# A change to a kernel

A Trainium2 kernel in Tile. Each change is traced through the code before it is run; then its result is given, and at the end why.

## The inputs

From the reference program:

~~~python
kernel_name = 'mk_prb_d2_jaxref_r4_18b752'
~~~

The reference program's inputs, by name, type and shape:

~~~text
L0_attn_x: float32 [8, 512, 256]
L0_attn_W_DKV: float32 [256, 64]
L0_attn_W_UK: float32 [64, 256]
L0_attn_W_UV: float32 [64, 256]
L0_attn_W_UQ: float32 [256, 256]
L0_attn_W_O: float32 [256, 256]
L0_ffn_w1_w: float32 [1024, 256]
L0_ffn_w1_s: float32 [1024]
L0_ffn_w2_w: float32 [1024, 256]
L0_ffn_w2_s: float32 [1024]
L0_ffn_h1_w: float32 [1024, 1024]
L0_ffn_h1_s: float32 [1024]
L0_ffn_h2_w: float32 [1024, 1024]
L0_ffn_h2_s: float32 [1024]
L0_ffn_w3_w: float32 [256, 1024]
L0_ffn_w3_s: float32 [256]
L1_attn_Wqkv: float32 [768, 256]
L1_attn_Wout: float32 [256, 256]
L1_attn_Wpos: float32 [16, 4]
L1_attn_coeffs: float32 [4, 101]
L1_ffn_controller: float32 [256, 16, 4]
L1_ffn_f1: float32 [256, 16, 4, 64]
L1_ffn_f2: float32 [16, 4, 64, 256]
L1_ffn_bias: float32 [16, 4, 64]
~~~

## The kernel

This version passes the check below. Parts that the changes do not touch are left out, as marked.

~~~python
from collections import deque
from contextlib import ExitStack
import numpy as np
import concourse.bass as bass
import concourse.tile as tile
from concourse import mybir
from concourse._compat import with_exitstack
from concourse.masks import make_identity
F32 = mybir.dt.float32
F32R = mybir.dt.float32r
I32 = mybir.dt.int32
BF16 = mybir.dt.bfloat16
AF = mybir.ActivationFunctionType
ALU = mybir.AluOpType
AX = mybir.AxisListType
PSUM = bass.MemoryType.PSUM
DRAM = bass.MemoryType.DRAM
P = 128
B, S, D = 8, 512, 256
NT = B * S // P
TPB = S // P
H, HD = 16, 16
LAT = 64
HID = 1024
NO = HID // P
NTAP, NFILT, RES = 101, 4, 128
ES, ESZ, NE = 64, 64, 16
SKEW = 896
BIG = 1e30
EPS = 1e-5
C_GM = 0
C_TIE = 8
C_REV = 24
C_CAUSAL = 152
C_AFTER = 664
C_ALL = 792
def shape_constants():
    p = np.arange(P)
    c = np.zeros((P, C_ALL), np.float32)
    c[:, C_GM : C_GM + 8] = (p // NE)[:, None] == np.arange(8)[None, :]
    c[:, C_TIE : C_TIE + NE] = np.float32(1e-6) * (np.arange(NE, dtype=np.float32) * np.float32(1.0 / (NE - 1)))
    c[:, C_REV : C_REV + P] = np.eye(P)[::-1]
    c[:, C_CAUSAL : C_CAUSAL + S] = np.where(np.arange(S)[None, :] - 384 > p[:, None], BIG, 0.0)
    c[:, C_AFTER : C_AFTER + P] = np.where(p[:, None] > p[None, :], BIG, 0.0)
    proto = np.arange(RES, dtype=np.float32) * np.float32(1.0 / (RES - 1))
    dist = np.abs(np.arange(2 * S - 1) - (S - 1)).astype(np.float32) / np.float32(S - 1)
    idx = np.clip(np.round(dist * np.float32(RES - 1)).astype(np.int32), 0, RES - 1)
    at = idx[None, :] - np.arange(NTAP)[:, None]
    ramp = np.zeros((NTAP, 2 * S), np.float32)
    ramp[:, : 2 * S - 1] = np.where(at >= 0, proto[np.maximum(at, 0)], 0.0)
    return c, ramp
@with_exitstack
def block_kernel(ctx: ExitStack, tc: tile.TileContext, a: dict, out: bass.AP):
    nc = tc.nc
    cpool = ctx.enter_context(tc.tile_pool(name="const", bufs=1))
    dram = ctx.enter_context(tc.tile_pool(name="dram", bufs=1, space=DRAM))
    turn = [0]
    def evacuate(dst, src):
        turn[0] ^= 1
        if turn[0]:
            nc.vector.tensor_copy(dst, src)
        else:
            nc.scalar.copy(dst, src)
    x = {}
    def fetch_x(pool, b, src):
        x[b] = pool.tile([P, TPB, D], F32, tag="x", name="x")
        nc.sync.dma_start(x[b], src[b * S : (b + 1) * S, :].rearrange("(t p) d -> p t d", p=P))
    def leave_x(b, dst):
        nc.sync.dma_start(dst[b * S : (b + 1) * S, :].rearrange("(t p) d -> p t d", p=P), x[b])
    x1d = dram.tile([B * S, D], F32, name="x1d")
    x2d = dram.tile([B * S, D], F32, name="x2d")
    xnd = dram.tile([B * P, 2 * S], F32, name="xnd")
    cst = cpool.tile([P, C_ALL], F32, name="cst")
    nc.scalar.dma_start(cst, a["cst"])
    ident = cpool.tile([P, P], F32, name="ident")
    make_identity(nc, ident)
    def load_k(pool, name, width, eng, k=D):
        t = pool.tile([P, k // P, width], F32, name=name)
        eng.dma_start(t, a[name].rearrange("(k p) n -> p k n", p=P))
        return t
    mv = cpool.tile([P, 2, NT, 2], F32, name="mv")
    rstd = cpool.tile([P, 2, NT], F32, name="rstd")
    def norm_stats(layer, b, pool):
        for _ in norm_steps(layer, b, pool):
            pass
    def norm_steps(layer, b, pool):
        for t in range(TPB):
            st = pool.tile([P, 6], F32, tag="bn", name="bn")
            nc.vector.bn_stats(st, x[b][:, t, :])
            nc.vector.bn_aggr(mv[:, layer, b * TPB + t, :], st)
        ve = pool.tile([P, TPB], F32, tag="ve", name="ve")
        nc.vector.tensor_scalar_add(ve, mv[:, layer, b * TPB : (b + 1) * TPB, 1], EPS)
        sd = pool.tile([P, TPB], F32, tag="sd", name="sd")
# ... lines 94 to 96 left out
        r0 = pool.tile([P, TPB], F32, tag="r0", name="r0")
        nc.vector.reciprocal(r0, sd)
        r2 = pool.tile([P, TPB], F32, tag="r2", name="r2")
# ... lines 100 to 103 left out
    def normalise(layer, b, t, dst):
        i = b * TPB + t
        nc.vector.tensor_scalar(
            dst, x[b][:, t, :], mv[:, layer, i, 0:1], rstd[:, layer, i : i + 1], ALU.subtract, ALU.mult
        )
    def transpose_tiles(srcs, dst, psum, tag):
        for _ in transpose_steps(srcs, dst, psum, tag, evacuate):
            pass
    def transpose_steps(srcs, dst, psum, tag, evacuate):
        for i in range(0, len(srcs), 2):
            ps = psum.tile([P, 2, 2, P], F32, tag=tag, name="xT_ps")
            for j in range(2):
                for d in range(2):
                    nc.tensor.transpose(ps[:, d, j, :], srcs[i + j][:, d * P : (d + 1) * P], ident)
            yield
            evacuate(
                dst[:, :, i * P : (i + 2) * P],
                ps.rearrange("p d j q -> p d (j q)"),
            )
            yield
    ROW_M = 96
    identb = cpool.tile([P, P], BF16, name="identb")
    nc.vector.tensor_copy(identb, ident)
    after = cpool.tile([P, P], BF16, name="after")
    nc.vector.tensor_copy(after, cst[:, C_AFTER : C_AFTER + P])
    def split(pool, ps, scale, dst):
        hi = pool.tile([P, S], F32R, tag="hi", name="hi")
        nc.scalar.activation(hi, ps, AF.Copy, scale=scale)
        lo = pool.tile([P, S], F32R, tag="lo", name="lo")
        nc.vector.scalar_tensor_tensor(lo, ps, scale, hi.bitcast(F32), ALU.mult, ALU.subtract)
        rows = dst.rearrange("(h l i) t -> l h i t", l=2, i=HD)
        for part, t in enumerate((hi, lo)):
            nc.sync.dma_start(rows[part], t.bitcast(F32))
    ORDERED = {mybir.EngineType.PE, mybir.EngineType.DVE, mybir.EngineType.Activation}
    class Attention:
        def __init__(self, st, causal, order, lag, stacks, bias_of, w_out, prep, done, cn_bufs):
            self.causal, self.order, self.lag, self.bias_of = causal, order, lag, bias_of
            self.w_out, self.prep, self.done = w_out, prep, done
            pool = lambda name, bufs, **k: st.enter_context(tc.tile_pool(name=name, bufs=bufs, **k))
            self.ps_s = pool("ps_s", 2, space=PSUM)
            self.ps_t = pool("ps_t", 3, space=PSUM)
            self.ps_c = pool("ps_c", 1, space=PSUM)
            self.ps_m = pool("ps_m", 2, space=PSUM)
            self.fixed = pool("stacks", 1)
            self.work = pool("aw", 2)
            self.pts = pool("pts", 10)
            self.prp = pool("prep", 2)
            self.cnp = pool("cn", cn_bufs)
            self.stacks = []
            for i in range(stacks):
                qs = self.fixed.tile([P, 4, S], F32R, name=f"qs{i}")
                ks = self.fixed.tile([P, 4, S], F32R, name=f"ks{i}")
                for t, v in ((qs, 0.0), (ks, -1.0)):
                    nc.gpsimd.memset(t[64:, :, :].bitcast(F32), 0.0)
                nc.gpsimd.memset(ks[ROW_M : ROW_M + 2, :, :].bitcast(F32), -1.0)
                self.stacks.append((qs, ks))
            self.vst = []
            for i in range(2 if causal else 1):
                v = self.fixed.tile([P, 4, TPB, 4, 2 * HD], F32, name=f"vst{i}")
                nc.gpsimd.memset(v, 1.0)
                self.vst.append(v)
            self.qd = {b: dram.tile([2 * D, S], F32, name=f"qd{int(causal)}{b}") for b in range(B)}
            self.kd = {b: dram.tile([2 * D, S], F32, name=f"kd{int(causal)}{b}") for b in range(B)}
            self.vd = {b: dram.tile([P, 4 * S], F32, name=f"vd{int(causal)}{b}") for b in range(B)}
            self.jobs = {}
            self.cn = {}
            self.tasks = deque()
        def keep_v(self, b, t, v_ps):
            nc.vector.tensor_copy(
                self.vst[b % len(self.vst)][:, :, t : t + 2, :, :HD].rearrange("p g j r e -> p j g r e"),
                v_ps.rearrange("p j (g r e) -> p j g r e", g=4, e=HD),
            )
        def leave_v(self, b):
            nc.sync.dma_start(self.vd[b], self.vst[b % len(self.vst)].rearrange("p g j r e -> p (g j r e)"))
        def load(self, t):
            if t >= len(self.order):
                return
            b, g = self.order[t]
            qs, ks = self.stacks[t % len(self.stacks)]
            rows = slice(g * 8 * HD, (g + 1) * 8 * HD)
            q = self.qd[b][rows, :].rearrange("(r p) t -> p r t", p=2 * HD)
            k = self.kd[b][rows, :].rearrange("(r p) t -> p r t", p=2 * HD)
            for i in range(2):
                nc.sync.dma_start(qs[32 * i : 32 * i + 32].bitcast(F32), q)
            nc.sync.dma_start(ks[0:32].bitcast(F32), k)
            nc.sync.dma_start(ks[32:48].bitcast(F32), k[16:32])
            nc.sync.dma_start(ks[48:64].bitcast(F32), k[0:16])
            v = self.work.tile([P, TPB, 4, 2 * HD], F32, tag="v", name="v", bufs=len(self.stacks))
            nc.sync.dma_start(v.rearrange("p j r e -> p (j r e)"), self.vd[b][:, g * S : (g + 1) * S])
            least = self.work.tile([P, TPB, 4], F32, tag="least", name="least", bufs=3)
            self.jobs[t] = {"qs": qs, "ks": ks, "v": v, "least": least, "p": {}}
        def first(self, s, r):
            t, c = divmod(s, 4)
            job = self.jobs[t]
            width = (c + 1) * P if self.causal else S
            n = max(width, 256)
            ps = self.ps_s.tile([P, S], F32, tag="s", name="s_ps")
            nc.tensor.matmul(
                ps[:, :n],
                lhsT=job["qs"][:ROW_M, r, c * P : (c + 1) * P],
                rhs=job["ks"][:ROW_M, r, :n],
                start=True,
                stop=True,
            )
            if self.causal:
                add = cst[:, C_CAUSAL + 384 - c * P : C_CAUSAL + S]
            else:
                add = self.bias_of(self.order[t][1], r, c)
            junk = self.work.tile([P, S], F32, tag="junk", name="junk")
            nc.vector.tensor_tensor_reduce(
                junk[:, :width], ps[:, :width], add, 1.0, 3e38, ALU.add, ALU.min, job["least"][:, c, r : r + 1]
            )
        def maxima(self, t):
            job = self.jobs[t]
            parts = self.work.tile([P, TPB, 2, 4], F32R, tag="parts", name="parts")
            nc.vector.tensor_copy(parts[:, :, 0, :], job["least"])
            nc.vector.tensor_tensor(parts[:, :, 1, :], job["least"], parts[:, :, 0, :].bitcast(F32), ALU.subtract)
            yield
            ps = self.ps_m.tile([8, S], F32, tag="m", name="m_ps")
            for c in range(TPB):
                nc.tensor.transpose(
                    ps[:, c * P : (c + 1) * P], parts[:, c].rearrange("p l r -> p (l r)").bitcast(F32), ident
                )
            yield True
            rows = self.work.tile([8, S], F32R, tag="rows", name="rows")
            nc.scalar.copy(rows, ps)
            for part in range(2):
                nc.sync.dma_start(
                    job["qs"][ROW_M + part : ROW_M + part + 1].bitcast(F32), rows[4 * part : 4 * part + 4, :].bitcast(F32)
                )
            yield
        def second(self, n, r):
            t, j = divmod(n, 4)
            job = self.jobs[t]
            lo = j * P if self.causal else 0
            base = min(lo, 256)
            ps = self.ps_t.tile([P, S], F32, tag="t", name="t_ps")
            nc.tensor.matmul(
                ps[:, base:],
                lhsT=job["ks"][:, r, j * P : (j + 1) * P],
                rhs=job["qs"][:, r, base:],
                start=True,
                stop=not self.causal,
            )
            pt = self.pts.tile([P, S], F32, tag="pt", name="pt")
            src = ps
            if self.causal:
                nc.tensor.matmul(ps[:, lo : lo + P], lhsT=identb, rhs=after, start=False, stop=True)
            else:
                nc.vector.tensor_tensor(pt, ps, self.bias_of(self.order[t][1], r, j), ALU.add)
                src = pt
            nc.scalar.activation(pt[:, lo:], src[:, lo:], AF.Exp, scale=-1.0)
            job["p"][j, r] = pt
        def weigh(self, n):
            t, j = divmod(n, 4)
            job = self.jobs[t]
            lo = j * P if self.causal else 0
            if j == 0:
                job["ctx"] = self.ps_c.tile([P, S], F32, tag="c", name="ctx_ps")
            for r in range(4):
                nc.tensor.matmul(
                    job["ctx"][32 * r : 32 * r + 32, lo:],
                    lhsT=job["v"][:, j, r, :],
                    rhs=job["p"].pop((j, r))[:, lo:],
                    start=(j == 0),
                    stop=(j == 3),
                )
        def finish(self, t):
            b, g = self.order[t]
            cx = self.work.tile([P, S], F32, tag="cx", name="cx")
            nc.scalar.copy(cx, self.jobs[t]["ctx"])
            del self.jobs[t]
            yield
            tp = self.ps_m.tile([P, TPB, P], F32, tag="m", name="tp_ps")
            for c in range(TPB):
                nc.tensor.transpose(tp[:, c, :], cx[:, c * P : (c + 1) * P], ident)
            yield True
            by_head = tp.rearrange("p c (r e) -> p c r e", e=2 * HD)
            inv = self.work.tile([P, TPB, 4], F32, tag="inv", name="inv")
            nc.vector.reciprocal(inv, by_head[:, :, :, HD])
            if b not in self.cn:
                self.cn[b] = self.cnp.tile([P, TPB, D], F32, tag="cn", name="cn")
            nc.vector.tensor_tensor(
                self.cn[b][:, :, g * 4 * HD : (g + 1) * 4 * HD].rearrange("p c (r e) -> p c r e", e=HD),
                by_head[:, :, :, :HD],
                inv.unsqueeze(3).to_broadcast([P, TPB, 4, HD]),
                ALU.mult,
            )
            yield
            if g < 3:
                return
            cn = self.cn.pop(b)
            cnT = self.work.tile([P, 2, S], F32, tag="cnT", name="cnT")
            for d in range(2):
                ps = self.ps_m.tile([P, S], F32, tag="m", name="ct_ps")
                for c in range(TPB):
                    nc.tensor.transpose(ps[:, c * P : (c + 1) * P], cn[:, c, d * P : (d + 1) * P], ident)
                yield True
                nc.scalar.copy(cnT[:, d, :], ps)
                yield
            for c in range(0, TPB, 2):
                ps = self.ps_m.tile([P, 2, D], F32, tag="m", name="o_ps")
                for i in range(2):
                    for d in range(2):
                        nc.tensor.matmul(
                            ps[:, i, :],
                            lhsT=cnT[:, d, (c + i) * P : (c + i + 1) * P],
                            rhs=self.w_out[:, d, :],
                            start=(d == 0),
                            stop=(d == 1),
                        )
                yield True
                nc.vector.tensor_add(x[b][:, c : c + 2, :], x[b][:, c : c + 2, :], ps)
                yield
            self.done(b)
        def run(self, extra):
            jobs = len(self.order)
            behind, urgent, held = deque(), deque(), [None]
            def advance(queue, n=1):
                for _ in range(n):
                    while queue:
                        try:
                            next(queue[0])
                            break
                        except StopIteration:
                            queue.popleft()
            def close():
                while held[0] or urgent or behind:
                    queue = held[0] or urgent or behind
                    try:
                        held[0] = queue if next(queue[0]) else None
                        return
                    except StopIteration:
                        queue.popleft()
                        held[0] = None
            for task in extra(-1):
                for _ in task:
                    pass
            self.load(0)
            for n in range(-self.lag, 4 * jobs + 1):
                s = n + self.lag
                if s < 4 * jobs and s % 4 == 0:
                    while self.tasks:
                        advance(self.tasks)
                    self.tasks.extend(extra(s // 4))
                if s < 4 * jobs and s % 4 == 2:
                    self.load(s // 4 + 1)
                for r in range(4):
                    if s < 4 * jobs:
                        self.first(s, r)
                    if 0 <= n < 4 * jobs:
                        self.second(n, r)
                    if r == 1 and 0 <= n - 1 < 4 * jobs:
                        self.weigh(n - 1)
                        if n % 4 == 0:
                            behind.append(self.finish(n // 4 - 1))
                    close()
                    advance(self.tasks)
                if s < 4 * jobs and s % 4 == 3:
                    urgent.append(self.maxima(s // 4))
            while behind or urgent:
                close()
    def project(pool, psum, tag, lhs_of, rhs_of, nk, n_chunks, keep):
        for m in range(n_chunks):
            ps = psum.tile([P, S], F32, tag=tag, name="proj_ps")
            for k in range(nk):
                nc.tensor.matmul(ps, lhsT=lhs_of(k, m), rhs=rhs_of(k), start=(k == 0), stop=(k == nk - 1))
            yield None
            keep(m, ps)
            yield None
    vbias = dram.tile([H, 2 * S], F32, name="vbias")
    with ExitStack() as layer0:
        wpool = layer0.enter_context(tc.tile_pool(name="ffw", bufs=1))
        scales = {}
        for name in ("s1", "s2", "sh1", "sh2"):
            scales[name] = wpool.tile([P, NO], F32, name=name)
            nc.gpsimd.dma_start(scales[name], a[name])
        s3 = wpool.tile([P, D], F32, name="s3")
        nc.gpsimd.dma_start(s3, a["s3"].partition_broadcast(P))
        ffw = (("w1T", D, HID), ("w2T", D, HID), ("h1T", HID, HID), ("h2T", HID, HID), ("w3T", HID, D))
        copied = {n: dram.tile([k, w], F32, name=f"{n}_c") for n, k, w in ffw}
        somed = dram.tile([P, 1], I32, name="somed")
        flag = wpool.tile([1, 1], I32, name="flag")
        def look_at_weights(pool):
            bits = pool.tile([P, HID], I32, name="bits")
            nc.vector.memset(bits, 0)
            for n, k, w in ffw:
                nc.gpsimd.dma_start(copied[n], a[n])
                rows = HID // w
                for r in range(0, k // P, rows):
                    st = pool.tile([P, rows, w], F32, tag="st", name="st", bufs=2)
                    nc.gpsimd.dma_start(st, a[n][r * P : (r + rows) * P, :].rearrange("(k p) n -> p k n", p=P))
                    yield
                    nc.vector.tensor_tensor(
                        bits, bits, st.rearrange("p k n -> p (k n)").bitcast(I32), ALU.bitwise_or
                    )
                    yield
            some = pool.tile([P, 1], I32, name="some")
            nc.vector.tensor_single_scalar(bits, bits, 4095, ALU.bitwise_and)
            nc.vector.tensor_reduce(some, bits, AX.X, ALU.max)
            nc.sync.dma_start(somed, some)
            row = pool.tile([1, P], I32, name="row")
            nc.sync.dma_start(row, somed.rearrange("p o -> o p"))
            nc.vector.tensor_reduce(flag, row, AX.X, ALU.max)
            yield
        with ExitStack() as st:
            qkvw = st.enter_context(tc.tile_pool(name="qkvw", bufs=1))
            wdkv = load_k(qkvw, "wdkv", LAT, nc.scalar)
            wuq = load_k(qkvw, "wuq", D, nc.scalar)
            wuk = qkvw.tile([LAT, D], F32, name="wuk")
            nc.scalar.dma_start(wuk, a["wuk"])
            wuv = qkvw.tile([LAT, D], F32, name="wuv")
            nc.scalar.dma_start(wuv, a["wuv"])
            wo = load_k(qkvw, "wo", D, nc.scalar)
            xpool = st.enter_context(tc.tile_pool(name="x0", bufs=4))
            sp = st.enter_context(tc.tile_pool(name="setup", bufs=1))
            looks = look_at_weights(sp)
            coef = sp.tile([NFILT, NTAP], F32, name="coef")
            nc.gpsimd.dma_start(coef, a["coeffs"])
            wpos = sp.tile([NFILT, H], F32, name="wpos")
            nc.gpsimd.dma_start(wpos, a["wposT"])
            def bias_by_distance():
                t_ps = att.ps_m.tile([NTAP, H], F32, tag="m", name="t_ps")
                nc.tensor.matmul(t_ps, lhsT=coef, rhs=wpos, start=True, stop=True)
                yield
                taps = sp.tile([NTAP, H], F32, name="taps")
                nc.vector.tensor_scalar_mul(taps, t_ps, -1.0)
                yield
                for i in range(2):
                    half = slice(i * S, (i + 1) * S)
                    ramp = sp.tile([NTAP, S], F32, tag="ramp", name="ramp")
                    nc.gpsimd.dma_start(ramp, a["ramp"][:, half])
                    vb_ps = att.ps_m.tile([H, S], F32, tag="m", name="vb_ps")
                    nc.tensor.matmul(vb_ps, lhsT=taps, rhs=ramp, start=True, stop=True)
                    yield
                    vb = sp.tile([H, S], F32, tag="vb", name="vb")
                    evacuate(vb, vb_ps)
                    nc.gpsimd.dma_start(vbias[:, half], vb)
                    yield
            def prep0(b):
                pool, psum = att.prp, att.ps_m
                fetch_x(xpool, b, a["x"])
                yield
                yield from norm_steps(0, b, pool)
                xn = [pool.tile([P, D], F32, tag="xn", name="xn", bufs=4) for _ in range(TPB)]
                for t in range(TPB):
                    normalise(0, b, t, xn[t])
                    if t % 2:
                        yield
                xnT = pool.tile([P, 2, S], F32, tag="xnT", name="xnT")
                for i in range(0, TPB, 2):
                    yield from transpose_steps(xn[i : i + 2], xnT[:, :, i * P : (i + 2) * P], psum, "m", evacuate)
                nc.sync.dma_start(xnd[b * P : (b + 1) * P, :], xnT.rearrange("p k n -> p (k n)"))
                c_ps = psum.tile([LAT, S], F32, tag="m", name="c_ps")
                for k in range(2):
                    nc.tensor.matmul(c_ps, lhsT=wdkv[:, k, :], rhs=xnT[:, k, :], start=(k == 0), stop=(k == 1))
                ckv = pool.tile([LAT, S], F32, tag="ckv", name="ckv")
                yield
                evacuate(ckv, c_ps)
                yield
                yield from project(
                    pool, psum, "m", lambda k, m: wuq[:, k, m * P : (m + 1) * P], lambda k: xnT[:, k, :], 2, 2,
                    lambda m, ps: split(pool, ps, -(HD**-0.5), att.qd[b][2 * m * P : 2 * (m + 1) * P, :]),
                )
                yield from project(
                    pool, psum, "m", lambda k, m: wuk[:, m * P : (m + 1) * P], lambda k: ckv, 1, 2,
                    lambda m, ps: split(pool, ps, 1.0, att.kd[b][2 * m * P : 2 * (m + 1) * P, :]),
                )
                for t in range(0, TPB, 2):
                    v_ps = psum.tile([P, 2, D], F32, tag="m", name="v_ps")
                    for j in range(2):
                        nc.tensor.matmul(
                            v_ps[:, j, :], lhsT=ckv[:, (t + j) * P : (t + j + 1) * P], rhs=wuv, start=True, stop=True
                        )
                    yield
                    att.keep_v(b, t, v_ps)
                    yield
                att.leave_v(b)
            def extra0(t):
                if t < 0:
                    return [prep0(0)]
                more = []
                if t % 4 == 0 and t // 4 + 1 < B:
                    more.append(prep0(t // 4 + 1))
                if t == 2:
                    more.append(bias_by_distance())
                if t % 4 in (2, 3):
                    more.append(next(looks, None) for _ in range(8))
                return more
            att = Attention(
                st, True, [(b, g) for b in range(B) for g in range(4)], 8, 4, None, wo, None, lambda b: leave_x(b, x1d), 2
            )
            with tc.manual_schedule(engines=ORDERED):
                att.run(extra0)
                for _ in looks:
                    pass
        def feed_forward(fast):
            WT = F32R if fast else F32
            with ExitStack() as st:
                wp = st.enter_context(tc.tile_pool(name="ffm", bufs=1))
                xin = st.enter_context(tc.tile_pool(name="ffx", bufs=2))
                hid = st.enter_context(tc.tile_pool(name="hid", bufs=2))
                tmp = st.enter_context(tc.tile_pool(name="fft", bufs=2))
                ps_f = st.enter_context(tc.tile_pool(name="ps_f", bufs=6, space=PSUM))
                ps_o = st.enter_context(tc.tile_pool(name="ps_o", bufs=2, space=PSUM))
                xT = {}
                def fetch(b):
                    xT[b] = xin.tile([P, 2, S], F32, tag="xT", name="xT")
                    nc.sync.dma_start(xT[b].rearrange("p k n -> p (k n)"), xnd[b * P : (b + 1) * P, :])
                    fetch_x(xin, b, x1d)
                fetch(0)
                ws = {}
                for n, k, w in ffw:
                    ws[n] = wp.tile([P, k // P, w], WT, name=f"{n}_m")
                    src = (copied[n] if fast else a[n]).rearrange("(k p) n -> p k n", p=P)
                    dst = ws[n].bitcast(F32) if fast else ws[n]
                    for q in range(0, k // P, 2):
                        nc.sync.dma_start(dst[:, q : q + 2, :], src[:, q : q + 2, :])
                def parts(t, k, value):
                    if not fast:
                        return
                    nc.vector.tensor_copy(t[0][:, k, :], value)
                    nc.vector.tensor_tensor(t[1][:, k, :], value, t[0][:, k, :].bitcast(F32), ALU.subtract)
                def hidden(n):
                    if fast:
                        return [hid.tile([P, n, S], F32R, tag=f"h{n}{i}", name=f"h{n}{i}") for i in range(2)]
                    return [hid.tile([P, n, S], F32, tag=f"h{n}", name=f"h{n}")]
                def product(ps, pairs):
                    for i, (l, r) in enumerate(pairs):
                        nc.tensor.matmul(ps, lhsT=l, rhs=r, start=(i == 0), stop=(i == len(pairs) - 1))
                for b in range(B):
# ... lines 535 to 543 left out
                    def place(t, o):
                        return tmp.tile([P, S], F32, tag="hf", name="hf") if fast else t[0][:, o, :]
                    for o in range(NO):
                        cols = slice(o * P, (o + 1) * P)
                        gate = ps_f.tile([P, S], F32, tag="f", name="gate")
                        product(gate, [(ws["w1T"][:, k, cols], p[:, k, :]) for k in range(2) for p in xs])
                        val = ps_f.tile([P, S], F32, tag="f", name="val")
                        product(val, [(ws["w2T"][:, k, cols], p[:, k, :]) for k in range(2) for p in xs])
                        sg = tmp.tile([P, S], F32, tag="sg", name="sg")
# ... lines 553 to 556 left out
                    for w, sc in (("h1T", "sh1"), ("h2T", "sh2")):
                        hb = hidden(NO)
                        for o in range(NO):
                            cols = slice(o * P, (o + 1) * P)
                            ps = ps_f.tile([P, S], F32, tag="f", name="hid_ps")
# ... lines 562 to 566 left out
                    for t in range(TPB):
                        rows = slice(t * P, (t + 1) * P)
                        ps = ps_o.tile([P, D], F32, tag="o", name="ffo")
                        product(ps, [(p[:, k, rows], ws["w3T"][:, k, :]) for k in range(NO) for p in ha])
                        y = tmp.tile([P, D], F32, tag="y", name="y")
# ... lines 572 to 580 left out
    x3d = dram.tile([B * S, D], F32, name="x3d")
    xn1d = dram.tile([B * S, D], F32, name="xn1d")
    with ExitStack() as st:
        lpool = st.enter_context(tc.tile_pool(name="l1", bufs=1))
        xpool = st.enter_context(tc.tile_pool(name="x1", bufs=2))
        bpool = st.enter_context(tc.tile_pool(name="bias", bufs=2))
        skp = st.enter_context(tc.tile_pool(name="skew", bufs=1))
# ... lines 588 to 590 left out
        def build_bias(g):
            bias[g] = []
            for r in range(4):
                h = 4 * g + r
                sk = skp.tile([P, SKEW], F32, tag="sk", name="sk")
                row = vbias[h : h + 1, 0:1]
                nc.sync.dma_start(sk, bass.AP(row.tensor, row.offset, [[1, P], [1, SKEW]]))
                t = bpool.tile([P, SKEW], F32, tag=f"bias{r}", name=f"bias{r}")
                bias[g].append(t)
                for i in range(2):
                    cols = slice(i * (SKEW // 2), (i + 1) * (SKEW // 2))
                    ps = att1.ps_m.tile([P, SKEW // 2], F32, tag="m", name="b_ps")
                    nc.tensor.matmul(ps, lhsT=cst[:, C_REV : C_REV + P], rhs=sk[:, cols], start=True, stop=True)
                    yield
                    nc.scalar.copy(t[:, cols], ps)
                    yield
        def prep1(b):
            pool, psum = att1.prp, att1.ps_m
            fetch_x(xpool, b, x2d)
            yield
            yield
            xn = pool.tile([P, TPB, D], F32, tag="xn", name="xn", bufs=1)
            for t in range(TPB):
                normalise(1, b, t, xn[:, t, :])
                if t % 2:
                    yield
            nc.sync.dma_start(xn1d[b * S : (b + 1) * S, :].rearrange("(t p) d -> p t d", p=P), xn)
            yield
            xt = pool.tile([P, 2, S], F32, tag="xt", name="xt", bufs=1)
            for i in range(0, TPB, 2):
                yield from transpose_steps(
                    [xn[:, i + j, :] for j in range(2)], xt[:, :, i * P : (i + 2) * P], psum, "m", nc.scalar.copy
                )
            for kind, dst, scale in ((0, att1.qd, -(HD**-0.5)), (1, att1.kd, 1.0)):
                yield from project(
                    pool,
                    psum,
                    "m",
                    lambda k, m: wqkv[:, k, kind * D + m * P : kind * D + (m + 1) * P],
                    lambda k: xt[:, k, :],
                    2,
                    2,
                    lambda m, ps: split(pool, ps, scale, dst[b][2 * m * P : 2 * (m + 1) * P, :]),
                )
            for t in range(0, TPB, 2):
                v_ps = psum.tile([P, 2, D], F32, tag="m", name="v_ps")
                for j in range(2):
                    for k in range(2):
                        nc.tensor.matmul(
                            v_ps[:, j, :],
                            lhsT=xt[:, k, (t + j) * P : (t + j + 1) * P],
                            rhs=wqkv[:, k, 2 * D : 3 * D],
                            start=(k == 0),
                            stop=(k == 1),
                        )
                yield
                att1.keep_v(b, t, v_ps)
                yield
            att1.leave_v(b)
        def extra1(t):
            if t < 0:
                return [prep1(0), build_bias(0), prep1(1)]
            more = []
            if t + 2 < B:
                more.append(prep1(t + 2))
            if t % B == 2 and t // B < 3:
                more.append(build_bias(t // B + 1))
            if t >= 3 * B - 1 and t < 4 * B - 1:
                fetch_x(xpool, t - (3 * B - 1), x2d)
            return more
        att1 = Attention(
            st,
            False,
            [(b, g) for g in range(4) for b in range(B)],
            6,
            3,
            lambda g, r, c: bias[g][r][:, (TPB - 1 - c) * P : (TPB - 1 - c) * P + S],
            wout,
            None,
            lambda b: leave_x(b, x3d),
            B,
        )
        with tc.manual_schedule(engines=ORDERED):
            att1.run(extra1)
    NG = 64
    TT = 8
    NQ = 4
    QS = ES // NQ
    with ExitStack() as st:
        fpool = st.enter_context(tc.tile_pool(name="experts", bufs=1))
        xpool = st.enter_context(tc.tile_pool(name="x", bufs=B))
        work = st.enter_context(tc.tile_pool(name="mw", bufs=2))
        one = st.enter_context(tc.tile_pool(name="mw1", bufs=1))
        ps_a = st.enter_context(tc.tile_pool(name="ps_a", bufs=2, space=PSUM))
        ps_b = st.enter_context(tc.tile_pool(name="ps_b", bufs=6, space=PSUM))
        ctrl = load_k(fpool, "ctrl", ES, nc.scalar)
        fbias = fpool.tile([P, ES // 2], F32, name="fbias")
        nc.scalar.dma_start(fbias, a["fbias"])
        f1, f2 = [], []
        for qd in range(NQ):
            t1 = fpool.tile([P, 2, QS * ESZ], F32, tag=f"f1_{qd}", name=f"f1_{qd}")
# ... lines 692 to 695 left out
            t2 = fpool.tile([P, QS // 2, D], F32, tag=f"f2_{qd}", name=f"f2_{qd}")
# ... lines 697 to 700 left out
        def tok(ch, tt):
            return ch * 2 + tt // TPB, tt % TPB
        def route(ch):
            perm_ps = ps_a.tile([P, TT, ES], F32, tag="a", name="perm_ps")
            for i in range(2):
                xt = one.tile([P, 2, S], F32, tag="xt", name="xt")
                transpose_tiles([xn1[2 * ch + i][:, t, :] for t in range(TPB)], xt, ps_a, "a")
                l_ps = ps_b.tile([ES, S], F32, tag="b", name="l_ps")
# ... lines 709 to 712 left out
                lg = work.tile([ES, S // NE, NE], F32, tag="lg", name="lg")
# ... lines 714 to 719 left out
                top = work.tile([ES, S // NE], F32, tag="top", name="top")
                nc.vector.tensor_reduce(top, lg, AX.X, ALU.max)
                won = work.tile([ES, S // NE, NE], F32, tag="won", name="won")
# ... lines 723 to 730 left out
            perm = work.tile([P, TT, ES], F32, tag="perm", name="perm")
            evacuate(perm, perm_ps)
            return perm
        def gather(ch, qd, perm):
            sel = work.tile([P, 2, QS, NG], F32, tag="sel", name="sel")
            permT = work.tile([P, TT, P], F32, tag="permT", name="permT")
            for t0 in range(0, TT, 4):
                pt_ps = ps_a.tile([P, 4, P], F32, tag="a", name="pmT_ps")
                for t1 in range(t0, t0 + 4, 2):
                    g_ps = ps_b.tile([P, 2, 2, P], F32, tag="b", name="g_ps")
                    for j in range(2):
                        tt = t1 + j
                        b, t = tok(ch, tt)
                        bd = work.tile([P, 8, QS], F32, tag="bd", name="bd", bufs=4)
# ... lines 745 to 766 left out
        def up(qd, sel):
            u_ps = ps_b.tile([P, QS // 2, NG], F32, tag="b", name="u_ps")
# ... lines 769 to 778 left out
            inner = work.tile([P, QS // 2, NG], F32, tag="inner", name="inner")
# ... lines 780 to 787 left out
        def combine(ch, qd, inner, permT):
            down = work.tile([P, 2, NG, QS], F32, tag="down", name="down")
            for d in range(2):
                d_ps = [ps_b.tile([P, QS // 2, NG], F32, tag="b", name="d_ps") for _ in range(2)]
# ... lines 792 to 805 left out
            for t1 in range(0, TT, 2):
                i_ps = ps_b.tile([P, 2, D], F32, tag="b", name="i_ps")
# ... lines 808 to 814 left out
                rows = work.tile([P, 2, D], F32, tag="rows", name="rows")
                evacuate(rows, i_ps)
                y_ps = ps_b.tile([P, 2, D], F32, tag="b", name="y_ps")
# ... lines 818 to 828 left out
        for b in range(B):
            xn1[b] = fpool.tile([P, TPB, D], F32, tag=f"xn{b}", name=f"xn1_{b}")
# ... lines 831 to 843 left out
def kernel(**inputs):
# ... lines 845 to 847 left out
    def columns(v):
        return v.reshape(-1, P).T
    cst, ramp = shape_constants()
# ... lines 851 to 880 left out
    for name, v in laid.items():
        v = np.ascontiguousarray(v)
        arrays[f"in_{name}"] = v
        args[name] = nc.dram_tensor(f"in_{name}", v.shape, mybir.dt.from_np(v.dtype), kind="ExternalInput").ap()
    out = nc.dram_tensor("out_0", (B * S, D), F32, kind="ExternalOutput").ap()
# ... lines 886 to 890 left out
~~~

## The check

Each version is built for the chip and then run in the instruction-level simulator with its race detector on. The run must end, and the outputs must be finite and agree with the reference within bounds. A version can fail by a data race, a semaphore race, a deadlock, NaN or inf, wrong values, a read of memory that it has not written, or a refusal by the build. The simulator fills memory that was never written with NaN and refuses most reads of bytes that still belong to an earlier tile. Tile gives a tile its slot at its first write; tiles of one tag take their slots in the order in which the code first writes them, while other ready work may be reordered; a deadlock over slots is found when the kernel is built.

## Change 1, to the kernel above

~~~diff
--- before.py
+++ after.py
@@ -32,8 +32,7 @@
 C_TIE = 8
 C_REV = 24
 C_CAUSAL = 152
-C_AFTER = 664
-C_ALL = 792
+C_ALL = 664
 def shape_constants():
     p = np.arange(P)
     c = np.zeros((P, C_ALL), np.float32)
@@ -41,7 +40,6 @@
     c[:, C_TIE : C_TIE + NE] = np.float32(1e-6) * (np.arange(NE, dtype=np.float32) * np.float32(1.0 / (NE - 1)))
     c[:, C_REV : C_REV + P] = np.eye(P)[::-1]
     c[:, C_CAUSAL : C_CAUSAL + S] = np.where(np.arange(S)[None, :] - 384 > p[:, None], BIG, 0.0)
-    c[:, C_AFTER : C_AFTER + P] = np.where(p[:, None] > p[None, :], BIG, 0.0)
     proto = np.arange(RES, dtype=np.float32) * np.float32(1.0 / (RES - 1))
     dist = np.abs(np.arange(2 * S - 1) - (S - 1)).astype(np.float32) / np.float32(S - 1)
     idx = np.clip(np.round(dist * np.float32(RES - 1)).astype(np.int32), 0, RES - 1)
@@ -122,10 +120,6 @@
             )
             yield
     ROW_M = 96
-    identb = cpool.tile([P, P], BF16, name="identb")
-    nc.vector.tensor_copy(identb, ident)
-    after = cpool.tile([P, P], BF16, name="after")
-    nc.vector.tensor_copy(after, cst[:, C_AFTER : C_AFTER + P])
     def split(pool, ps, scale, dst):
         hi = pool.tile([P, S], F32R, tag="hi", name="hi")
         nc.scalar.activation(hi, ps, AF.Copy, scale=scale)
@@ -134,9 +128,16 @@
         rows = dst.rearrange("(h l i) t -> l h i t", l=2, i=HD)
         for part, t in enumerate((hi, lo)):
             nc.sync.dma_start(rows[part], t.bitcast(F32))
-    ORDERED = {mybir.EngineType.PE, mybir.EngineType.DVE, mybir.EngineType.Activation}
+    ORDERED = {
+        mybir.EngineType.PE,
+        mybir.EngineType.DVE,
+        mybir.EngineType.Activation,
+        mybir.EngineType.Pool,
+        mybir.EngineType.SP,
+    }
     class Attention:
         def __init__(self, st, causal, order, lag, stacks, bias_of, w_out, prep, done, cn_bufs):
+            self.late = 3 if causal else 1
             self.causal, self.order, self.lag, self.bias_of = causal, order, lag, bias_of
             self.w_out, self.prep, self.done = w_out, prep, done
             pool = lambda name, bufs, **k: st.enter_context(tc.tile_pool(name=name, bufs=bufs, **k))
@@ -146,28 +147,30 @@
             self.ps_m = pool("ps_m", 2, space=PSUM)
             self.fixed = pool("stacks", 1)
             self.work = pool("aw", 2)
-            self.pts = pool("pts", 10)
+            self.pts = pool("pts", 3)
             self.prp = pool("prep", 2)
             self.cnp = pool("cn", cn_bufs)
             self.stacks = []
             for i in range(stacks):
                 qs = self.fixed.tile([P, 4, S], F32R, name=f"qs{i}")
                 ks = self.fixed.tile([P, 4, S], F32R, name=f"ks{i}")
-                for t, v in ((qs, 0.0), (ks, -1.0)):
-                    nc.gpsimd.memset(t[64:, :, :].bitcast(F32), 0.0)
-                nc.gpsimd.memset(ks[ROW_M : ROW_M + 2, :, :].bitcast(F32), -1.0)
                 self.stacks.append((qs, ks))
             self.vst = []
             for i in range(2 if causal else 1):
-                v = self.fixed.tile([P, 4, TPB, 4, 2 * HD], F32, name=f"vst{i}")
-                nc.gpsimd.memset(v, 1.0)
-                self.vst.append(v)
+                self.vst.append(self.fixed.tile([P, 4, TPB, 4, 2 * HD], F32, name=f"vst{i}"))
             self.qd = {b: dram.tile([2 * D, S], F32, name=f"qd{int(causal)}{b}") for b in range(B)}
             self.kd = {b: dram.tile([2 * D, S], F32, name=f"kd{int(causal)}{b}") for b in range(B)}
             self.vd = {b: dram.tile([P, 4 * S], F32, name=f"vd{int(causal)}{b}") for b in range(B)}
             self.jobs = {}
             self.cn = {}
             self.tasks = deque()
+        def clear(self, i):
+            qs, ks = self.stacks[i]
+            nc.gpsimd.memset(qs[64:, :, :].bitcast(F32), 0.0)
+            nc.gpsimd.memset(ks[64:, :, :].bitcast(F32), 0.0)
+            nc.gpsimd.memset(ks[ROW_M : ROW_M + 2, :, :].bitcast(F32), -1.0)
+            if i < len(self.vst):
+                nc.gpsimd.memset(self.vst[i], 1.0)
         def keep_v(self, b, t, v_ps):
             nc.vector.tensor_copy(
                 self.vst[b % len(self.vst)][:, :, t : t + 2, :, :HD].rearrange("p g j r e -> p j g r e"),
@@ -179,6 +182,8 @@
             if t >= len(self.order):
                 return
             b, g = self.order[t]
+            if 0 < t < len(self.stacks):
+                self.clear(t)
             qs, ks = self.stacks[t % len(self.stacks)]
             rows = slice(g * 8 * HD, (g + 1) * 8 * HD)
             q = self.qd[b][rows, :].rearrange("(r p) t -> p r t", p=2 * HD)
@@ -188,7 +193,7 @@
             nc.sync.dma_start(ks[0:32].bitcast(F32), k)
             nc.sync.dma_start(ks[32:48].bitcast(F32), k[16:32])
             nc.sync.dma_start(ks[48:64].bitcast(F32), k[0:16])
-            v = self.work.tile([P, TPB, 4, 2 * HD], F32, tag="v", name="v", bufs=len(self.stacks))
+            v = self.work.tile([P, TPB, 4, 2 * HD], F32, tag="v", name="v", bufs=len(self.stacks) + 1)
             nc.sync.dma_start(v.rearrange("p j r e -> p (j r e)"), self.vd[b][:, g * S : (g + 1) * S])
             least = self.work.tile([P, TPB, 4], F32, tag="least", name="least", bufs=3)
             self.jobs[t] = {"qs": qs, "ks": ks, "v": v, "least": least, "p": {}}
@@ -197,7 +202,12 @@
             job = self.jobs[t]
             width = (c + 1) * P if self.causal else S
             n = max(width, 256)
-            ps = self.ps_s.tile([P, S], F32, tag="s", name="s_ps")
+            if n == 256:
+                if r % 2 == 0:
+                    job["s"] = self.ps_s.tile([P, S], F32, tag="s", name="s_ps")
+                ps = job["s"][:, r % 2 * n : r % 2 * n + n]
+            else:
+                ps = self.ps_s.tile([P, S], F32, tag="s", name="s_ps")
             nc.tensor.matmul(
                 ps[:, :n],
                 lhsT=job["qs"][:ROW_M, r, c * P : (c + 1) * P],
@@ -237,23 +247,43 @@
             job = self.jobs[t]
             lo = j * P if self.causal else 0
             base = min(lo, 256)
-            ps = self.ps_t.tile([P, S], F32, tag="t", name="t_ps")
+            if r == 0:
+                job["p"][j] = self.pts.tile([P, 4, S], F32, tag="pt", name="pt")
+            pt = job["p"][j]
+            pair = base == 256
+            if not pair or r % 2 == 0:
+                job["t"] = self.ps_t.tile([P, S], F32, tag="t", name="t_ps")
+            ps = job["t"]
+            at = 256 * (1 - r % 2) if pair else 0
             nc.tensor.matmul(
-                ps[:, base:],
+                ps[:, base - at : S - at],
                 lhsT=job["ks"][:, r, j * P : (j + 1) * P],
                 rhs=job["qs"][:, r, base:],
                 start=True,
-                stop=not self.causal,
+                stop=True,
             )
-            pt = self.pts.tile([P, S], F32, tag="pt", name="pt")
-            src = ps
-            if self.causal:
-                nc.tensor.matmul(ps[:, lo : lo + P], lhsT=identb, rhs=after, start=False, stop=True)
-            else:
-                nc.vector.tensor_tensor(pt, ps, self.bias_of(self.order[t][1], r, j), ALU.add)
-                src = pt
-            nc.scalar.activation(pt[:, lo:], src[:, lo:], AF.Exp, scale=-1.0)
-            job["p"][j, r] = pt
+            if not self.causal:
+                nc.vector.tensor_tensor(pt[:, r, :], ps, self.bias_of(self.order[t][1], r, j), ALU.add)
+                nc.scalar.activation(pt[:, r, :], pt[:, r, :], AF.Exp, scale=-1.0)
+            elif not pair:
+                nc.scalar.activation(pt[:, r, lo:], ps[:, lo:], AF.Exp, scale=-1.0)
+            elif r % 2:
+                nc.scalar.activation(
+                    pt[:, r - 1 : r + 1, lo:],
+                    ps.rearrange("p (r q) -> p r q", r=2)[:, :, lo - 256 :],
+                    AF.Exp,
+                    scale=-1.0,
+                )
+            if self.causal and r == 3:
+                nc.gpsimd.affine_select(
+                    out=pt[:, :, lo : lo + P],
+                    in_=pt[:, :, lo : lo + P],
+                    pattern=[[0, 4], [1, P]],
+                    compare_op=ALU.is_ge,
+                    fill=0.0,
+                    base=0,
+                    channel_multiplier=-1,
+                )
         def weigh(self, n):
             t, j = divmod(n, 4)
             job = self.jobs[t]
@@ -264,7 +294,7 @@
                 nc.tensor.matmul(
                     job["ctx"][32 * r : 32 * r + 32, lo:],
                     lhsT=job["v"][:, j, r, :],
-                    rhs=job["p"].pop((j, r))[:, lo:],
+                    rhs=job["p"][j][:, r, lo:],
                     start=(j == 0),
                     stop=(j == 3),
                 )
@@ -293,7 +323,7 @@
             if g < 3:
                 return
             cn = self.cn.pop(b)
-            cnT = self.work.tile([P, 2, S], F32, tag="cnT", name="cnT")
+            cnT = self.work.tile([P, 2, S], F32, tag="cnT", name="cnT", bufs=1)
             for d in range(2):
                 ps = self.ps_m.tile([P, S], F32, tag="m", name="ct_ps")
                 for c in range(TPB):
@@ -336,6 +366,7 @@
                     except StopIteration:
                         queue.popleft()
                         held[0] = None
+            self.clear(0)
             for task in extra(-1):
                 for _ in task:
                     pass
@@ -353,7 +384,7 @@
                         self.first(s, r)
                     if 0 <= n < 4 * jobs:
                         self.second(n, r)
-                    if r == 1 and 0 <= n - 1 < 4 * jobs:
+                    if r == self.late and 0 <= n - 1 < 4 * jobs:
                         self.weigh(n - 1)
                         if n % 4 == 0:
                             behind.append(self.finish(n // 4 - 1))
@@ -387,23 +418,25 @@
         def look_at_weights(pool):
             bits = pool.tile([P, HID], I32, name="bits")
             nc.vector.memset(bits, 0)
+            behind = None
             for n, k, w in ffw:
-                nc.gpsimd.dma_start(copied[n], a[n])
+                nc.sync.dma_start(copied[n], a[n])
                 rows = HID // w
                 for r in range(0, k // P, rows):
                     st = pool.tile([P, rows, w], F32, tag="st", name="st", bufs=2)
-                    nc.gpsimd.dma_start(st, a[n][r * P : (r + rows) * P, :].rearrange("(k p) n -> p k n", p=P))
+                    nc.sync.dma_start(st, a[n][r * P : (r + rows) * P, :].rearrange("(k p) n -> p k n", p=P))
+                    if behind is not None:
+                        nc.vector.tensor_tensor(bits, bits, behind, ALU.bitwise_or)
+                    behind = st.rearrange("p k n -> p (k n)").bitcast(I32)
                     yield
-                    nc.vector.tensor_tensor(
-                        bits, bits, st.rearrange("p k n -> p (k n)").bitcast(I32), ALU.bitwise_or
-                    )
-                    yield
+            nc.vector.tensor_tensor(bits, bits, behind, ALU.bitwise_or)
             some = pool.tile([P, 1], I32, name="some")
             nc.vector.tensor_single_scalar(bits, bits, 4095, ALU.bitwise_and)
             nc.vector.tensor_reduce(some, bits, AX.X, ALU.max)
             nc.sync.dma_start(somed, some)
             row = pool.tile([1, P], I32, name="row")
             nc.sync.dma_start(row, somed.rearrange("p o -> o p"))
+            yield
             nc.vector.tensor_reduce(flag, row, AX.X, ALU.max)
             yield
         with ExitStack() as st:
@@ -415,7 +448,7 @@
             wuv = qkvw.tile([LAT, D], F32, name="wuv")
             nc.scalar.dma_start(wuv, a["wuv"])
             wo = load_k(qkvw, "wo", D, nc.scalar)
-            xpool = st.enter_context(tc.tile_pool(name="x0", bufs=4))
+            xpool = st.enter_context(tc.tile_pool(name="x0", bufs=3))
             sp = st.enter_context(tc.tile_pool(name="setup", bufs=1))
             looks = look_at_weights(sp)
             coef = sp.tile([NFILT, NTAP], F32, name="coef")
@@ -487,8 +520,8 @@
                     more.append(prep0(t // 4 + 1))
                 if t == 2:
                     more.append(bias_by_distance())
-                if t % 4 in (2, 3):
-                    more.append(next(looks, None) for _ in range(8))
+                if t % 4:
+                    more.append(next(looks, None) for _ in range(1 + (t > 16)))
                 return more
             att = Attention(
                 st, True, [(b, g) for b in range(B) for g in range(4)], 8, 4, None, wo, None, lambda b: leave_x(b, x1d), 2
@@ -496,7 +529,7 @@
             with tc.manual_schedule(engines=ORDERED):
                 att.run(extra0)
                 for _ in looks:
-                    pass
+                    raise RuntimeError("weights left unseen")
         def feed_forward(fast):
             WT = F32R if fast else F32
             with ExitStack() as st:
~~~

### Trace

1. Hunks in order.
- Constants: `C_AFTER` goes and `C_ALL` becomes 664; the `after` fill, `identb` and `after` tiles go.
- `ORDERED` gains Pool and SP; `self.late` is 3 (causal) or 1.
- `pts` goes from 10 tiles of 2 KiB to 3 of 8 KiB. Memsets move into `clear(i)`, called from `run` and `load`; tag `v` gets one more buffer.
- `first` pairs two 256-column results in one PSUM bank; `second` pairs likewise for j = 2, 3, loses the mask matmul and gains `affine_select`.
- `weigh` indexes `job["p"][j]` and runs at `r == self.late`; `cnT` drops to one buffer.
- `look_at_weights` loads on SP, one step behind; `x0` drops to 3; the `looks` tasks are respaced, with a raise if any yield remains.

2. Constants. The causal slice ends at 152+512 = 664, exactly the new `C_ALL`. Printed uses of `identb` and `after` are all removed. This closes.

3. Does `clear` come too late? `clear(0)` precedes `extra(-1)`, so `vst[0]` holds ones before `keep_v`. `clear(1)` runs in `load(1)` at s=2, after 8 task advances. `prep0(1)` begins at s=0, and its `keep_v` needs at least 1 (fetch) + 2 (normalise) + 4 (transposes) + 2 (ckv) + 8 (projects) + 1 = 18 advances even with no yields from `norm_steps` (partly left out). The memset therefore precedes the values. Stacks 1 to 3 are cleared before their own load DMAs, and rows 64 to 127 are written before `second` reads all 128 partitions. No unwritten read here.

4. `first`, causal c=0: r=0 allocates the bank and uses columns 0:256; r=1 uses 256:512. The second `start=True` clears written bits, not data, as the Trainium skill's PSUM page says, and the r=0 group is already complete. The reader on DVE and the writer on PE share a bank of one tile, whose dependencies are tracked. At c=2, n=384 and the old route applies. Sound.

5. `second`, causal. j=0: base 0; j=1: base 128, `at` 0, columns 128:512. j=2, r=0: `at`=256, so columns 0:256; r=1: columns 256:512. The exp reads `[:, :, 0:]`, two runs of 256, into `pt[:, 0:2, 256:]`. For j=3 the start is 128, two runs of 128 into 384:512. Shapes agree. `affine_select` at r=3 keeps q - p >= 0, the complement of the removed `p > q` mask, and acts on SBUF, legal for Pool. Could exp overflow on masked keys? That needs a gap near 88 with normalised inputs; improbable.

6. `pts` slots: at step n the tile n is taken at r=0 while n-1 is live; n-2 was weighed at step n-1, r=3. Two are live out of three. `weigh` with j=0 reuses the single `ps_c` bank at step 4t+1, r=3. The previous `finish` is appended at step 4t, r=3, and the very next `close` finds `maxima` exhausted and performs the copy. Program order suffices there.

7. `looks`: yields are 2+2+8+8+2 = 22, plus 2 = 24. Calls: t = 1..15 with t%4 nonzero give 12; t = 17..31 give 12 of 2 each = 24; 36 in all. The raise is not reached. The third `st` is loaded after the OR of the first, so two slots serve.

8. Space. Layer 1 in bytes: constants 3936, wqkv and wout about 8192 (their lines are left out), x 8192, bias 28672, skew 3584, fixed 57344, work 25152, pts 24576, prep 16384, cn 32768. That is 208800 against about 212,800. The net growth is 4096+2048-4096-1024 = 1024. Layer 0 shrinks. It fits on the visible terms.

9. SP now keeps program order inside `manual_schedule`. Is there a DMA on SP whose slot is released only by something later in the program? Layer 0: `x0` with 3 slots. `prep0(b+3)` fetches at t=4b+8, s=16b+32. The job 4b+3 finishes its last weigh at n=16b+16, s=16b+24, and `leave_x` follows near s=16b+27. The release is earlier. `v` with 5 buffers: `load(t+5)` at s=4t+18 against the last weigh at s=4t+12. Closed for layer 0.

10. Layer 1, loads: stack reuse by `load(t+3)` at s=4t+10, after the last `second` at s=4t+9. `v`, 4 buffers: s=4t+14 against s=4t+10. Both close.

11. Layer 1, x. The pool is `tile_pool(name="x1", bufs=2)`, unchanged. `extra1` calls `fetch_x(xpool, t - (3 * B - 1), x2d)` directly for t=23..30. Thus t=23 (s=92) fetches x[0], t=24 (s=96) x[1], and t=25 (s=100) x[2], which needs the slot of x[0].

12. When is x[0] released? Order is g outer, b inner, so (b=0, g=3) is job 24. Its last weigh is `weigh(99)` at n=100, and with lag 6 that is s=106. `finish(24)` then does `tensor_add(x[0]...)` after seven or more yields, around s=108 to 109, then `done(0)` issues `leave_x(0, x3d)` on `nc.sync`. All of that follows s=100 in program order.

13. So on SP the order is: fetch x[2] (s=100), load(26) (s=102), the maxima row DMAs, and later `leave_x(0)`. The fetch waits for x[0]'s slot; the slot waits for `leave_x(0)`, which stands behind the fetch on the same ordered queue. Could another slot free up? Both slots hold x[0] and x[1], and x[1] is left even later. Earlier, SP was outside `ORDERED`, so the fetch could be put off while loads and stores went ahead; that freedom is now removed.

14. Forecast. Masks, pairs, memsets, counts and visible space hold. The one certain fault is the refetch of x[2] in layer 1: two slots, a fetch placed at s=100, a release after s=106, and both the fetch and the releasing store pinned in order on SP. A slot cycle of this kind should be found when the kernel is built, ahead of any numerical result.

Verdict before the run: it deadlocks (chance of passing: 6 in 100).

### Result

The version deadlocked.

~~~text
DeadlockException: Deadlock detected!
Tile x_18626 (needed by I-18627, InstDMACopy from kernel.py::65) is waiting for a slot of tag 'x' (without tag= or offset=, a tile's tag is its name) of pool 'x1' (bufs=2); all of that tag's slots are held by x_18264, x_18445.
If the tiles on a line above must be live at the same time, raise bufs= for their tag or give some of them another tag.
  line 919, in kernel: with tile.TileContext(nc) as tc:
~~~

## Trying a fix

Steps 11 to 13 hold: x_18264 and x_18445 are x[0] and x[1], x_18626 is x[2], I-18627 its fetch at s=100. Each later refetch must follow the store two batches back; counting slots alone, a third buffer would still fail at x[3], s=104.

~~~diff
--- before.py
+++ after.py
@@ -689,7 +689,11 @@
             if t % B == 2 and t // B < 3:
                 more.append(build_bias(t // B + 1))
-            if t >= 3 * B - 1 and t < 4 * B - 1:
+            if t >= 3 * B - 1 and t < 3 * B + 1:
                 fetch_x(xpool, t - (3 * B - 1), x2d)
             return more
+        def done1(b):
+            leave_x(b, x3d)
+            if b + 2 < B:
+                fetch_x(xpool, b + 2, x2d)
         att1 = Attention(
             st,
@@ -701,5 +705,5 @@
             wout,
             None,
-            lambda b: leave_x(b, x3d),
+            done1,
             B,
         )
~~~

Only x[0] and x[1] are fetched ahead. `done1(0)`, at s=109, stores x[0] and then fetches x[2] into its slot; `finish(26)` first adds to x[2] at s=117. Each further batch shifts by four, through x[7]. SP order now agrees with the releases, and space is unchanged. The remaining risk is a second fault behind the build stop, such as a race in the paired banks or the new mask; the recount of the other slots found none. Chance of passing: 85 in 100.

The patched version passed the check.

The run confirms that the cycle is gone and that nothing hidden behind the build stop fails the check; the patched version was not run on a chip. The patch cures the fault. It gives up no prefetch: with two slots, x[2] to x[7] could never be fetched before the store two batches back had freed a slot, and the patch only puts each fetch after that store in program order. The message does not name the batches; that the three tiles are x[0], x[1] and x[2] is read from the order of the fetches, and the passing patch, which moves only the refetches of x[2] to x[7], bears it out. The failure of a third buffer at x[3] was recounted by slots alone, not run.

## Why change 1 failed

The rule that decides the case is a slot wait inside a fixed program order: an instruction that waits for a slot must not precede, on its own ordered engine, an instruction that frees the slot or one that the freeing depends on. It comes from the code and the message. Before the change the same fetch stood in `extra1`, but SP was outside `ORDERED`, so the fetch could be held back while other SP work went on.

On a chip. The build stops while the instructions are being ordered, so no program exists and nothing reaches a chip.

The trace in hindsight. The forecast of a deadlock was right, and steps 11 to 13 decided it. The space total of 208800 and the net growth of 1024 bytes in step 8 recount correctly, as do the 24 yields against 36 calls in step 7.

Step 8 used left-out lines for `wqkv` and `wout`, step 3 met the partly left-out `norm_steps`, and step 5 guessed that exp does not overflow on masked keys. The deadlock settles none of these. The patched version keeps those lines and passed, so none of them fails the check. The trace named no second fault, and the passing run shows none.

To carry over. When a change puts a DMA-issuing engine under a fixed program order, check each prefetch on that engine: with N slots for its tag, no use that must end before the slot is free may stand behind the fetch on that engine, or depend, directly or through other engines, on an instruction that does. A last use on another engine that depends on nothing behind the fetch may stand later in the code.
